# A change to a kernel

A Trainium2 kernel in raw Bass. Each change is traced through the code before it is run; then its result is given, and at the end why.

## The inputs

From the reference program:

~~~python
kernel_name = 'mk_sandwich_d1_jaxref_r8_e17496'
_drawn_inputs = setup_inputs
def setup_inputs(seed: int=0):
    np.random.seed(seed)
    _w = jnp.asarray
    def _L0_attn_setup():
        import math
        import jax, jax.numpy as jnp
        import numpy as np
        N_HEADS = 16
        D_EMBED = 128
        key = jax.random.key(seed)
        ks = jax.random.split(key, 5)
        b, l, d = (2, 256, D_EMBED)
        return {'x': jax.random.normal(ks[0], (b, l, d), dtype=jnp.float32), 'w_in': jax.random.normal(ks[1], (3 * d, d), dtype=jnp.float32) * 0.02, 'b_in': jax.random.normal(ks[2], (3 * d,), dtype=jnp.float32) * 0.02, 'w_out': jax.random.normal(ks[3], (d, d), dtype=jnp.float32) * 0.02, 'b_out': jax.random.normal(ks[4], (d,), dtype=jnp.float32) * 0.02}
    _L0_attn_in = _L0_attn_setup()
    def _L0_ffn_setup():
        import jax, jax.numpy as jnp
        import numpy as np
        E = 8
        K = 2
        D = 128
        H = 342
        B, S = (2, 256)
        def _moe_forward(x, centroid, Wg, bg, W1, b1, W2, b2):
            T = x.shape[0] * x.shape[1]
            xs = x.reshape(T, D)
            d2 = jnp.sum(xs * xs, axis=-1, keepdims=True) + jnp.sum(centroid * centroid, axis=-1)[None, :] - 2.0 * (xs @ centroid.T)
            dist = jnp.sqrt(jnp.maximum(d2, 1e-12))
            w, sel = jax.lax.top_k(dist, K)
            w = jax.nn.softmax(w.astype(jnp.float32), axis=1).astype(x.dtype)
            we = jnp.zeros((T, E), dtype=x.dtype).at[jnp.arange(T)[:, None], sel].add(w)
            out = jnp.zeros_like(xs)
            for e in range(E):
                h = jax.nn.silu(xs @ Wg[e] + bg[e]) * (xs @ W1[e] + b1[e])
                out = out + we[:, e:e + 1] * (h @ W2[e] + b2[e])
            return out.reshape(x.shape)
        key = jax.random.key(seed)
        ks = jax.random.split(key, 9)
        scale = 0.02
        return {'x': jax.random.normal(ks[0], (B, S, D), dtype=jnp.float32), 'centroid': jax.random.normal(ks[1], (E, D), dtype=jnp.float32), 'Wg': jax.random.normal(ks[2], (E, D, H), dtype=jnp.float32) * scale, 'bg': jnp.zeros((E, H), dtype=jnp.float32), 'W1': jax.random.normal(ks[3], (E, D, H), dtype=jnp.float32) * scale, 'b1': jnp.zeros((E, H), dtype=jnp.float32), 'W2': jax.random.normal(ks[4], (E, H, D), dtype=jnp.float32) * scale, 'b2': jnp.zeros((E, D), dtype=jnp.float32)}
    _L0_ffn_in = _L0_ffn_setup()
    _d = {'L0_attn_x': _L0_attn_in['x'], 'L0_attn_w_in': _L0_attn_in['w_in'], 'L0_attn_b_in': _L0_attn_in['b_in'], 'L0_attn_w_out': _L0_attn_in['w_out'], 'L0_attn_b_out': _L0_attn_in['b_out'], 'L0_ffn_centroid': _L0_ffn_in['centroid'], 'L0_ffn_Wg': _L0_ffn_in['Wg'], 'L0_ffn_bg': _L0_ffn_in['bg'], 'L0_ffn_W1': _L0_ffn_in['W1'], 'L0_ffn_b1': _L0_ffn_in['b1'], 'L0_ffn_W2': _L0_ffn_in['W2'], 'L0_ffn_b2': _L0_ffn_in['b2']}
    _x0 = _d['L0_attn_x']
    _d['L0_attn_x'] = jax.random.normal(jax.random.fold_in(jax.random.key(seed), 1), (8, 256, 128), dtype=_x0.dtype)
    del _x0
    return _d
def setup_inputs(seed=0):
    import zlib
    import numpy as np
    out = dict(_drawn_inputs(seed))
    spreads = {'L0_ffn_bg': (0.0, 0.293), 'L0_ffn_b1': (0.0, 0.282), 'L0_ffn_b2': (0.0, 0.1)}
    factors = {}
    for name, (base, spread) in spreads.items():
        noise = np.random.default_rng([zlib.crc32(name.encode()), seed]).standard_normal(out[name].shape)
        drawn = base * np.exp(spread * noise) if base else spread * noise
        out[name] = jnp.asarray(drawn.astype(out[name].dtype))
    for name, factor in factors.items():
        out[name] = (out[name] * factor).astype(out[name].dtype)
    return out
~~~

## The kernel

This version passes the check below. Parts that the changes do not touch are left out, as marked.

~~~python
import concourse.bass as bass
from concourse import mybir
from contextlib import ExitStack
def need(eng, sem, value):
    if isinstance(value, int) and value <= 0:
        return
    eng.wait_ge(sem, value)
def sandwich_layer(nc, x, w_qk, b_qk, w_v, b_v, w_o, b_o, cent, wg, bg, w1, b1, w2, b2, parts, head_rows,
                   ident_in, iota_in, out):
    fp32, fp32r, u32 = mybir.dt.float32, mybir.dt.float32r, mybir.dt.uint32
    ALU, ACT, AX = mybir.AluOpType, mybir.ActivationFunctionType, mybir.AxisListType
    NB, L, D = x.shape
    T = L // 128
    E, _, H = wg.shape
    HC = 3
    HP = H // HC
    NH = 16
    HD = D // NH
    G = 4
    NU = NH * T // 2
    QK = 2 * G
    SCALE = float(HD) ** -0.5
    EPS = 1e-5
    LAST = NB - 1
    X2T_AT, X2HI_AT, X2LO_AT, YW_AT = 3, 9, 10, (6, 8, 12)
    ctx = ExitStack()
    with ctx:
        def sb(name, shape, dt=fp32):
            return ctx.enter_context(nc.sbuf_tensor(name, shape, dt))
        def sem(name):
            return ctx.enter_context(nc.semaphore(name))
        ident = sb("ident", [128, 128])
        iota = sb("iota", [128, T, E])
        part_sel = sb("part_sel", [128, 4])
        head_sel = sb("head_sel", [128, 4])
        wqkv_raw = sb("wqkv_raw", [128, QK + 1, 128])
        wqkv_hi = sb("wqkv_hi", [128, QK + 1, 128], fp32r)
        wqkv_lo = sb("wqkv_lo", [128, QK + 1, 128], fp32r)
        bqk_raw = sb("bqk_raw", [128, QK])
        bqk_sb = sb("bqk_sb", [128, QK])
        bv_sb = sb("bv_sb", [128, D])
        wo_sb = sb("wo_sb", [128, D])
        bo_sb = sb("bo_sb", [128, D])
        cent_sb = sb("cent_sb", [128, E])
# ... lines 45 to 49 left out
        w_raw = [sb(f"w_raw{i}", [128, E, H]) for i in range(2)]
        w_hi = [sb(f"w_hi{i}", [128, E, H], fp32r) for i in range(2)]
        w_lo = [sb(f"w_lo{i}", [128, E, H], fp32r) for i in range(2)]
# ... lines 53 to 60 left out
        xn = sb("xn", [128, T, D])
        xnT_hi = sb("xnT_hi", [128, L], fp32r)
        xnT_lo = sb("xnT_lo", [128, L], fp32r)
        y_qk = sb("y_qk", [128, QK, L])
        y_sign = sb("y_sign", [128, QK, L], fp32r)
        qk_part = sb("qk_part", [128, QK, L], fp32r)
        q_head = sb("q_head", [128, G, 4, L], fp32r)
# ... lines 68 to 107 left out
        psum = ctx.enter_context(nc.psum_tensor("psum", [128, 8, 512], fp32))
        misc = [psum[:, 6, :], psum[:, 7, :]]
        def gu_bank(e):
            return psum[:, 3 * (e % 2):3 * (e % 2) + 3, :].rearrange("p a b -> p (a b)")
        UP_AT = (4, 5, 3)
        def score_bank(u):
            return psum[:, (0, 1, 3, 4)[u % 4], :]
        def y_bank(pair):
            return psum[:, 2 + 3 * (pair % 2), :]
        consts_in = sem("consts_in")
# ... lines 118 to 125 left out
        out_sent = sem("out_sent")
        fills = sem("fills")
        bqk_scaled = sem("bqk_scaled")
        cent_sq_done = sem("cent_sq_done")
        cent_ps_ready = sem("cent_ps_ready")
        cent_norm_done = sem("cent_norm_done")
        w_hi_done = sem("w_hi_done")
        w_lo_done = sem("w_lo_done")
# ... lines 134 to 142 left out
        cent_lo_done = sem("cent_lo_done")
        qk_ps = sem("qk_ps")
        qk_read = sem("qk_read")
        sign_ready = sem("sign_ready")
        part_ready = sem("part_ready")
        q_head_ready = sem("q_head_ready")
        v_ps = sem("v_ps")
        v_ready = sem("v_ready")
        scores_ready = sem("scores_ready")
        max_ready = sem("max_ready")
# ... lines 153 to 168 left out
        dot_read = sem("dot_read")
# ... lines 170 to 186 left out
        N_CONST, N_QK, N_PROJ, N_MOE, N_W2 = 3 * 16, 3 * 16, 4 * 16, 2 * 16, 2 * 16
        block = ctx.enter_context(nc.Block())
        def stages(eng, stage):
            stage(0, 0)
            stage(1, 1)
            with eng.Fori(1, NB // 2 - 1) as r:
                stage(2 * r, 0)
                stage(2 * r + 1, 1)
            for s in range(NB - 2, NB + 2):
                stage(s, s % 2)
        def kind(s):
            if not isinstance(s, int):
                return True, True, True
            return s < NB, 1 <= s <= NB, s >= 2
        @block.sync
        def _(sp):
            sp.dma_start(x_ln[:, 0, :, :], x[0].rearrange("(t p) d -> p t d", p=128)).then_inc(x_in[0], 16)
            sp.dma_start(ident[:, :], ident_in).then_inc(ident_in_sem, 16)
            sp.dma_start(wqkv_raw[:, 0:QK, :], w_qk).then_inc(qk_w_in, 16)
            sp.dma_start(wqkv_raw[:, QK, :], w_v).then_inc(qk_w_in, 16)
            sp.dma_start(bqk_raw[:, :], b_qk).then_inc(qk_w_in, 16)
            sp.dma_start(part_sel[:, :], parts).then_inc(consts_in, 16)
            sp.dma_start(head_sel[:, :], head_rows).then_inc(consts_in, 16)
            sp.dma_start(iota[:, :, :], iota_in).then_inc(consts_in, 16)
            sp.dma_start(bv_sb[:, :], b_v).then_inc(proj_w_in, 16)
            sp.dma_start(x_ln[:, 1, :, :], x[1].rearrange("(t p) d -> p t d", p=128)).then_inc(x_in[1], 16)
            sp.dma_start(x_res[:, :, :], x[0].rearrange("(t p) d -> p t d", p=128)).then_inc(res_in, 16)
            sp.dma_start(wo_sb[:, :], w_o).then_inc(proj_w_in, 16)
            sp.dma_start(bo_sb[:, :], b_o).then_inc(proj_w_in, 16)
            sp.dma_start(cent_sb[:, :], cent).then_inc(proj_w_in, 16)
            sp.dma_start(w_raw[0][:, :, :], wg.rearrange("e d h -> d e h")).then_inc(w_raw_in[0], 16)
            sp.dma_start(w_raw[1][:, :, :], w1.rearrange("e d h -> d e h")).then_inc(w_raw_in[1], 16)
            sp.dma_start(bg_sb[:, :, :], bg).then_inc(moe_b_in, 16)
            sp.dma_start(b1_sb[:, :, :], b1).then_inc(moe_b_in, 16)
            sp.dma_start(w2_sb[0:HP, :, :, :], w2.rearrange("e (c p) d -> p e c d", p=HP)).then_inc(moe_w2_in, 16)
            sp.dma_start(w2_sb[HP:HP + 1, :, 0, :], b2.rearrange("(a e) d -> a e d", a=1)).then_inc(moe_w2_in, 16)
            def load(b, par):
                need(sp, xn_ready, b - 1)
                sp.dma_start(x_ln[:, par, :, :],
                             x[bass.ds(b, 1), :, :].rearrange("b (t p) d -> p (b t) d", p=128)).then_inc(x_in[par], 16)
            def load_residual(b):
                need(sp, x1_ready, b)
                sp.dma_start(x_res[:, :, :],
                             x[bass.ds(b, 1), :, :].rearrange("b (t p) d -> p (b t) d", p=128)).then_inc(res_in, 16)
            def store(b, par):
                need(sp, out_ready, b + 1)
                sp.dma_start(out[bass.ds(b, 1), :, :].rearrange("b (t p) d -> p (b t) d", p=128),
                             out_sb[:, par, :, :]).then_inc(out_sent, 16)
            def turn(st, par):
                if not isinstance(st, int) or st <= LAST - 2:
                    load(st + 2, par)
                if not isinstance(st, int) or st >= 2:
                    store(st - 2, par)
                if not isinstance(st, int) or st < LAST:
                    if not isinstance(st, int):
                        sp.wait_ge(out_sent, 16 * (st - 1))
                    load_residual(st + 1)
            stages(sp, turn)
            sp.wait_ge(out_sent, 16 * NB)
        @block.tensor
        def _(pe):
            def transpose_rows(bank, rows, done):
                for t in range(T):
                    last = nc.tensor.transpose(bank[:, t * 128:(t + 1) * 128], rows[:, t, :], ident[:, :])
                last.then_inc(done, 1)
            def product(dst, sta_hi, sta_lo, mov_hi, mov_lo):
                nc.tensor.matmul(dst, sta_hi, mov_hi, start=True, stop=False)
                nc.tensor.matmul(dst, sta_hi, mov_lo, start=False, stop=False)
                return nc.tensor.matmul(dst, sta_lo, mov_hi, start=False, stop=True)
            def project_transpose(b):
                need(pe, xn_ready, b + 1)
                transpose_rows(misc[0], xn, xnT_ps)
            def project_qk(b, i):
                pe.wait_ge(qk_read, 8 * b + 2 * (i - 1)) if i >= 2 else None
                for n in range(2):
                    last = product(misc[i % 2][:, n * L:(n + 1) * L], wqkv_hi[:, 2 * i + n, :],
                                   wqkv_lo[:, 2 * i + n, :], xnT_hi[:, :], xnT_lo[:, :])
                last.then_inc(qk_ps, 1)
            def project_v(b):
                pe.wait_ge(qk_read, 8 * b + 6)
                for t in range(T):
                    rows = slice(t * 128, (t + 1) * 128)
                    last = product(misc[0][:, t * D:(t + 1) * D], xnT_hi[:, rows], xnT_lo[:, rows],
                                   wqkv_hi[:, QK, :], wqkv_lo[:, QK, :])
                last.then_inc(v_ps, 1)
            def scores(s, u):
                t, g, half = u // (2 * G), u // 2 % G, u % 2
                if u == 0:
                    pe.wait_ge(part_ready, 2 * s + 2)
                if t == 0 and half == 0:
                    pe.wait_ge(q_head_ready, G * s + g + 1)
                if u < 4:
                    need(pe, h_ready, E * (s - 2) + E - 1 + u // 2)
                else:
                    pe.wait_ge(exp_done, NU * s + u - 3)
                for n in range(2):
                    last = nc.tensor.matmul(score_bank(u)[:, n * L:(n + 1) * L],
                                            q_head[:, g, 2 * half + n, t * 128:(t + 1) * 128], qk_part[:, G + g, :],
                                            start=True, stop=True)
                last.then_inc(scores_ready, 1)
            def second_product(b, e):
                if e == 0:
# ... lines 289 to 301 left out
            def gate_up(b, e):
                if e < 2:
                    pe.wait_ge(exp_done, NU * (LAST + 1) if isinstance(b, int) and b == LAST
                               else NU * (b + 2) - 2 + 2 * e)
                    need(pe, y_w_ready, (E // 2) * b - 1 + e)
                if e == 0:
                    pe.wait_ge(x2_lo_ready, b + 1)
                if e >= 2:
                    pe.wait_ge(h_ready, E * b + e - 1)
                bank = gu_bank(e)
                for c in range(HC):
                    for m in range(2):
                        hi = w_hi[m][:, e, c * HP:(c + 1) * HP]
                        lo = w_lo[m][:, e, c * HP:(c + 1) * HP]
                        at = UP_AT[c] if m else c
                        dst = bank[0:HP, at * L:(at + 1) * L]
                        last = product(dst, hi, lo, x2_hi[:, :], x2_lo[:, :])
                last.then_inc(gu_ps, 1)
            def stage(s, par):
# ... lines 321 to 326 left out
                for e in range(E):
# ... lines 328 to 342 left out
                    if has_gu and e == 6:
                        pe.wait_ge(x2_lo_ready, s)
                        for t in range(T):
                            rows = slice(t * 128, (t + 1) * 128)
                            last = product(misc[1][:, t * E:(t + 1) * E], x2_hi[:, rows], x2_lo[:, rows],
                                           cent_hi[:, :], cent_lo[:, :])
                        last.then_inc(dot_ps, 1)
                if has_proj:
                    pe.wait_ge(xnT_lo_ready, s + 2)
                    project_qk(s + 1, 0)
                    need(pe, dot_read, s)
                    project_qk(s + 1, 1)
                if isinstance(s, int) and s == 1:
                    pe.wait_ge(w_lo_done, 2 * E)
                    pe.wait_ge(moe_w2_in, N_W2)
                for e in range(E):
                    if has_gu:
                        gate_up(s - 1, e)
                    if e == 0 and has_proj:
                        project_qk(s + 1, 2)
                    if e == 1 and has_proj:
                        project_qk(s + 1, 3)
                    if e == 2 and has_scores:
                        if has_proj:
                            pe.wait_ge(qk_read, 8 * (s + 1) + 8)
                        else:
                            pe.wait_ge(dot_read, s)
                        pe.wait_ge(opt_ready, s + 1)
                        transpose_rows(misc[1], opt, optT_ps)
                    if e == 3 and has_proj:
                        project_v(s + 1)
                    if e == 4 and has_scores:
                        pe.wait_ge(optT_ready, s + 1)
                        for t in range(T):
                            last = nc.tensor.matmul(misc[1][:, t * D:(t + 1) * D], optT[:, t * 128:(t + 1) * 128],
                                                    wo_sb[:, :], start=True, stop=True)
                        last.then_inc(attn_ps, 1)
            pe.wait_ge(ident_in_sem, 16)
            project_transpose(0)
# ... lines 382 to 389 left out
            pe.wait_ge(fills, 5)
            pe.wait_ge(qk_read, 8)
            nc.tensor.matmul(misc[1][:, 0:E], ones[:, :], cent_sq[:, :], start=True, stop=True).then_inc(cent_ps_ready, 1)
            stages(pe, stage)
        @block.scalar
        def _(act):
            def evacuate_xnT(b):
                act.wait_ge(xnT_ps, b + 1)
                need(act, v_ps, b)
                nc.scalar.activation(xnT_hi[:, :], misc[0][:, 0:L], ACT.Copy).then_inc(xnT_hi_ready, 1)
            def evacuate_qk(b, i):
                act.wait_ge(qk_ps, 4 * b + i + 1)
                if i == 0:
                    need(act, part_ready, 2 * b)
                for n in range(2):
                    g = 2 * i + n
                    nc.scalar.activation(y_qk[:, g, :], misc[i % 2][:, n * L:(n + 1) * L], ACT.Identity,
                                         bias=bqk_sb[:, g:g + 1], scale=SCALE if g < G else 1.0).then_inc(qk_read, 1)
            def exps(s, u):
                act.wait_ge(max_ready, NU * s + u + 1)
                if u == 0:
                    need(act, att_w_done, s)
                for n in range(2):
                    tile = score_bank(u)[:, n * L:(n + 1) * L]
                    last = nc.scalar.activation(tile, tile, ACT.Exp, bias=neg_max[:, u, n:n + 1],
                                                accum_out=row_sum[:, 2 * u + n:2 * u + n + 1])
                last.then_inc(exp_done, 1)
            def gate_silu(b, e):
                act.wait_ge(gu_ps, E * b + e + 1)
                if e >= 2:
                    act.wait_ge(h_ready, E * b + e - 1)
                else:
                    need(act, h_ready, E * b + e - 1)
                for c in range(HC):
                    nc.scalar.activation(silu[:, e % 2, c, :], gu_bank(e)[0:HP, c * L:(c + 1) * L], ACT.Silu,
                                                bias=bg_sb[:, e, c:c + 1]).then_inc(silu_done, 1)
            def stage(s, par):
# ... lines 427 to 429 left out
                if has_y:
                    act.wait_ge(delta_ready, s - 1)
                    nc.scalar.activation(e_delta[:, :], delta[:, par, :], ACT.Exp).then_inc(e_delta_ready, 1)
                for u in range(NU):
                    if has_scores:
                        exps(s, u)
                    if has_gu and u == X2HI_AT:
                        act.wait_ge(x2T_ps, s)
                        need(act, gu_ps, E * (s - 1))
                        nc.scalar.activation(x2_hi[:, :], misc[0][:, 0:L], ACT.Copy).then_inc(x2_hi_ready, 1)
                    if has_proj and u == 3:
                        evacuate_xnT(s + 1)
                if isinstance(s, int) and s == 1:
                    act.wait_ge(moe_b_in, N_MOE)
                nc.scalar.preload_act_table(ACT.Silu)
                if has_proj:
                    evacuate_qk(s + 1, 0)
                    evacuate_qk(s + 1, 1)
                for e in range(E):
                    if has_gu:
                        gate_silu(s - 1, e)
                    if e == 0 and has_proj:
                        evacuate_qk(s + 1, 2)
                    if e == 1 and has_proj:
                        evacuate_qk(s + 1, 3)
                    if e == 3 and has_scores:
                        act.wait_ge(optT_ps, s + 1)
                        need(act, attn_ps, s)
                        nc.scalar.activation(optT[:, :], misc[1][:, 0:L], ACT.Copy).then_inc(optT_ready, 1)
                if not isinstance(s, int) or s <= NB:
                    nc.scalar.preload_act_table(ACT.Exp)
            evacuate_xnT(0)
            act.wait_ge(bqk_scaled, 2)
            for i in range(QK // 2):
                evacuate_qk(0, i)
            stages(act, stage)
        @block.vector
        def _(dve):
            def ln_stats(k, src, b):
                step, n = ln_step[k], 5
                for t in range(T):
                    nc.vector.bn_stats(stats[k][:, t, :], src[:, t, :]).then_inc(step, 1)
                dve.wait_ge(step, n * b + 2)
                nc.vector.memset(spare[:, :], 0.0)
                for t in range(T):
                    nc.vector.bn_aggr(mean_var[k][:, t, :], stats[k][:, t, :]).then_inc(step, 1)
                dve.wait_ge(step, n * b + 4)
                nc.vector.tensor_scalar(var_eps[k][:, :], mean_var[k][:, :, 1], EPS, None, ALU.add).then_inc(step, 1)
            def ln_scale(k, dst, src, b, done):
                dve.wait_ge(ln_rstd[k], b + 1)
                for t in range(T):
                    last = nc.vector.tensor_scalar(dst[:, t, :], src[:, t, :], mean_var[k][:, t, 0:1],
                                                   rstd[k][:, t:t + 1], ALU.subtract, ALU.mult)
                last.then_inc(done, 1)
            def norm_input_stats(b, par):
                dve.wait_ge(x_in[par], 16 * ((b - par) // 2 + 1) if isinstance(b, int) else (b - par) * 8 + 16)
                ln_stats("in", x_ln[:, par, :, :], b)
            def norm_input(b, par):
                need(dve, xnT_ps, b)
                ln_scale("in", xn, x_ln[:, par, :, :], b, xn_ready)
            def split_qk(b, side):
                grp = slice(G * side, G * side + G)
                if side:
                    need(dve, scores_ready, NU * b)
                else:
                    need(dve, q_head_ready, G * b)
                dve.wait_ge(sign_ready, 2 * b + side + 1)
                nc.vector.scalar_tensor_tensor(qk_part[:, grp, :], y_qk[:, grp, :], part_sel[:, 2 * side:2 * side + 1],
                                               y_sign[:, grp, :].bitcast(fp32), ALU.mult, ALU.add).then_inc(part_ready, 1)
            def take_v(b):
                dve.wait_ge(v_ps, b + 1)
                need(dve, opt_ready, b)
                nc.vector.tensor_tensor(v_sb[:, :, :], misc[0][:, 0:T * D].rearrange("p (t d) -> p t d", t=T),
                                        bv_sb[:, :].unsqueeze(1).to_broadcast([128, T, D]), ALU.add).then_inc(v_ready, 1)
            def row_max(s, u):
                dve.wait_ge(scores_ready, NU * s + u + 1)
                nc.vector.tensor_reduce(neg_max[:, u, :], score_bank(u).rearrange("p (n m) -> p n m", n=2),
                                        AX.X, ALU.max, negate=True).then_inc(max_ready, 1)
            def weight_values(b):
                dve.wait_ge(exp_done, NU * (b + 1))
                nc.vector.reciprocal(rec_sum[:, :], row_sum[:, :]).then_inc(rec_done, 1)
                dve.wait_ge(rec_done, b + 1)
                nc.vector.tensor_tensor(att_w[:, :], row_sum[:, :], rec_sum[:, :], ALU.mult).then_inc(att_w_done, 1)
                dve.wait_ge(att_w_done, b + 1)
                dve.wait_ge(v_ready, b + 1)
                need(dve, optT_ps, b)
                nc.vector.tensor_tensor(opt[:, :, :].rearrange("p t (h d) -> p (t h) d", d=HD),
                                        v_sb[:, :, :].rearrange("p t (h d) -> p (t h) d", d=HD),
                                        att_w[:, :].unsqueeze(2).to_broadcast([128, T * NH, HD]),
                                        ALU.mult).then_inc(opt_ready, 1)
            def take_attn(b):
                dve.wait_ge(attn_ps, b + 1)
                nc.vector.tensor_tensor(attn[:, :, :], misc[1][:, 0:T * D].rearrange("p (t d) -> p t d", t=T),
                                        bo_sb[:, :].unsqueeze(1).to_broadcast([128, T, D]), ALU.add).then_inc(attn_ready, 1)
                dve.wait_ge(attn_ready, b + 1)
                ln_stats("attn", attn, b)
            def add_attn(b, par):
                ln_scale("attn", attn_n, attn, b, attn_n_ready)
                dve.wait_ge(attn_n_ready, b + 1)
                need(dve, out_ready, b - 1)
                dve.wait_ge(res_in, 16 * (b + 1))
                nc.vector.tensor_tensor(x1[:, par, :, :], x_res[:, :, :], attn_n[:, :, :], ALU.add).then_inc(x1_ready, 1)
            def mid_stats(b, par):
                dve.wait_ge(x1_ready, b + 1)
                ln_stats("mid", x1[:, par, :, :], b)
            def norm_mid(b, par):
                need(dve, x2T_ps, b)
                ln_scale("mid", x2, x1[:, par, :, :], b, x2_ready)
                dve.wait_ge(x2_ready, b + 1)
                need(dve, dist_step, 2 * b)
                for t in range(T):
                    last = nc.vector.scalar_tensor_tensor(x2_junk[:, t, :], x2[:, t, :], 1.0, x2[:, t, :],
                                                          ALU.mult, ALU.mult, accum_out=x2_norm[:, t:t + 1])
                last.then_inc(x2_norm_done, 1)
            def rest_of_x2(b):
                dve.wait_ge(x2_hi_ready, b + 1)
                nc.vector.tensor_tensor(x2_lo[:, :], misc[0][:, 0:L], x2_hi[:, :].bitcast(fp32), ALU.subtract)\
                    .then_inc(x2_lo_ready, 1)
            def rest_of_xnT(b):
                dve.wait_ge(xnT_hi_ready, b + 1)
                nc.vector.tensor_tensor(xnT_lo[:, :], misc[0][:, 0:L], xnT_hi[:, :].bitcast(fp32), ALU.subtract)\
                    .then_inc(xnT_lo_ready, 1)
            def square_distance(b):
                dve.wait_ge(dot_ps, b + 1)
                dve.wait_ge(x2_norm_done, b + 1)
                nc.vector.scalar_tensor_tensor(dot_d[:, :, :], misc[1][:, 0:T * E].rearrange("p (t e) -> p t e", t=T),
                                               -2.0, cent_norm[:, :, :], ALU.mult, ALU.add).then_inc(dot_read, 1)
                dve.wait_ge(dot_read, b + 1)
                nc.vector.tensor_tensor(dist_sum[:, :, :], dot_d[:, :, :],
                                        x2_norm[:, :].unsqueeze(2).to_broadcast([128, T, E]), ALU.add).then_inc(dist_step, 1)
                dve.wait_ge(dist_step, 2 * b + 1)
                nc.vector.tensor_scalar(dist_sq[:, :, :], dist_sum[:, :, :], 1e-12, None, ALU.max).then_inc(dist_step, 1)
            def route(b, par):
                dve.wait_ge(dist_ready, b + 1)
                nc.vector.memset(spare[:, :], 0.0)
                for t in range(T):
                    nc.vector.max(top[:, t, :], dist[:, t, :]).then_inc(route_step, 1)
                dve.wait_ge(route_step, 6 * b + 2)
                nc.vector.tensor_tensor(delta[:, par, :], top[:, :, 1], top[:, :, 0], ALU.subtract).then_inc(delta_ready, 1)
                for t in range(T):
                    nc.vector.max_index(top_idx[:, t, :], top[:, t, :], dist[:, t, :]).then_inc(route_step, 1)
                dve.wait_ge(route_step, 6 * b + 4)
                nc.vector.tensor_copy(top_idf[:, :, :], top_idx[:, :, 0:2]).then_inc(route_step, 1)
                dve.wait_ge(route_step, 6 * b + 5)
                for k in range(2):
                    last = nc.vector.tensor_tensor(pick[:, par, k, :, :], iota[:, :, :],
                                                   top_idf[:, :, k:k + 1].to_broadcast([128, T, E]), ALU.is_equal)
                last.then_inc(route_step, 1)
            def hidden(b, e):
                if e == 0:
                    need(dve, y_ps, (E // 2) * b)
                for c in range(HC):
                    dve.wait_ge(silu_done, (E * b + e) * HC + c + 1)
                    last = nc.vector.scalar_tensor_tensor(h_sb[0:HP, e, c, :],
                                                          gu_bank(e)[0:HP, UP_AT[c] * L:(UP_AT[c] + 1) * L],
                                                          b1_sb[:, e, c:c + 1], silu[:, e % 2, c, :], ALU.add, ALU.mult)
                last.then_inc(h_ready, 1)
            def weight_outputs(b, pair):
                dve.wait_ge(y_ps, (E // 2) * b + pair + 1)
                if pair == 0:
                    dve.wait_ge(we_ready, b + 1)
                if pair >= 2:
                    dve.wait_ge(acc_step, (E - 1) * b + 2 * pair - 3)
                nc.vector.tensor_tensor(y_w[:, pair % 2, :, :, :].rearrange("p a t d -> p (a t) d"),
                                        y_bank(pair).rearrange("p (a d) -> p a d", d=D),
                                        we[:, 2 * pair:2 * pair + 2, :].rearrange("p a t -> p (a t)").unsqueeze(2)
                                        .to_broadcast([128, 2 * T, D]),
                                        ALU.mult).then_inc(y_w_ready, 1)
            def finish_stats(b):
                dve.wait_ge(acc_step, (E - 1) * (b + 1))
                ln_stats("moe", acc[:, :].rearrange("p (t d) -> p t d", t=T), b)
            def finish_scale(b, par):
                need(dve, out_ready, b)
                ln_scale("moe", acc_n, acc[:, :].rearrange("p (t d) -> p t d", t=T), b, acc_n_ready)
            def stage(s, par):
# ... lines 605 to 607 left out
                for u in range(NU):
                    if has_scores and (u >= 2 or isinstance(s, int) and s == 0):
                        row_max(s, u)
                    if isinstance(s, int) and s == 0:
                        split_weights(u % 2, u // 2)
                    if has_gu and u == 3:
                        norm_mid(s - 1, 1 - par)
                    if has_proj and u == 5:
# ... lines 616 to 630 left out
                for e in range(E):
# ... lines 632 to 641 left out
                        finish_scale(s - 2, par)
                    if e == 2 and has_gu:
                        route(s - 1, 1 - par)
                    if e == 2 and has_proj:
                        split_qk(s + 1, 0)
                    if e == 3 and has_proj:
                        split_qk(s + 1, 1)
                    if e == 4 and has_proj:
                        take_v(s + 1)
                    if e == 5 and has_scores:
                        take_attn(s)
                    if e == 6 and has_scores:
                        add_attn(s, par)
                    if e == 7 and has_scores:
                        mid_stats(s, par)
            def split_weights(m, e):
                if e == 0:
                    dve.wait_ge(w_raw_in[m], 16)
                nc.vector.tensor_copy(w_hi[m][:, e, :], w_raw[m][:, e, :]).then_inc(w_hi_done, 1)
                dve.wait_ge(w_hi_done, 2 * e + m + 1)
                nc.vector.tensor_tensor(w_lo[m][:, e, :], w_raw[m][:, e, :], w_hi[m][:, e, :].bitcast(fp32),
                                        ALU.subtract).then_inc(w_lo_done, 1)
            norm_input_stats(0, 0)
            norm_input(0, 0)
            norm_input_stats(1, 1)
            dve.wait_ge(qk_w_in, N_QK)
            half = (QK + 1) // 2
            for n, grp in enumerate((slice(0, half), slice(half, QK + 1))):
                nc.vector.tensor_copy(wqkv_hi[:, grp, :], wqkv_raw[:, grp, :]).then_inc(wqkv_hi_done, 1)
                dve.wait_ge(wqkv_hi_done, n + 1)
                nc.vector.tensor_tensor(wqkv_lo[:, grp, :], wqkv_raw[:, grp, :], wqkv_hi[:, grp, :].bitcast(fp32),
                                        ALU.subtract).then_inc(wqkv_lo_done, 1)
                if n == 0:
                    rest_of_xnT(0)
                    nc.vector.tensor_scalar(bqk_sb[:, 0:G], bqk_raw[:, 0:G], SCALE, None, ALU.mult).then_inc(bqk_scaled, 1)
                    nc.vector.tensor_copy(bqk_sb[:, G:QK], bqk_raw[:, G:QK]).then_inc(bqk_scaled, 1)
            norm_input(1, 1)
            dve.wait_ge(proj_w_in, N_PROJ)
            nc.vector.tensor_tensor(cent_sq[:, :], cent_sb[:, :], cent_sb[:, :], ALU.mult).then_inc(cent_sq_done, 1)
            nc.vector.tensor_copy(cent_hi[:, :], cent_sb[:, :]).then_inc(cent_hi_done, 1)
            dve.wait_ge(cent_hi_done, 1)
            nc.vector.tensor_tensor(cent_lo[:, :], cent_sb[:, :], cent_hi[:, :].bitcast(fp32), ALU.subtract)\
                .then_inc(cent_lo_done, 1)
            dve.wait_ge(consts_in, N_CONST)
            split_qk(0, 0)
            split_qk(0, 1)
            take_v(0)
            dve.wait_ge(cent_ps_ready, 1)
            for t in range(T):
                nc.vector.tensor_copy(cent_norm[:, t, :], misc[1][:, 0:E]).then_inc(cent_norm_done, 1)
            stages(dve, stage)
        @block.gpsimd
        def _(pool):
            def ln_root(k, b):
                pool.wait_ge(ln_step[k], 5 * b + 5)
                nc.gpsimd.tensor_tensor(rstd[k][:, :], var_eps[k][:, :], rsqrt_pow[:, :], ALU.pow).then_inc(ln_rstd[k], 1)
            def mask_heads(b, g):
                pool.wait_ge(part_ready, 2 * b + 1)
                if g == 0:
                    need(pool, scores_ready, NU * b)
                nc.gpsimd.tensor_tensor(q_head[:, g, :, :],
                                        qk_part[:, g, :].bitcast(fp32).unsqueeze(1).to_broadcast([128, 4, L]),
                                        head_sel[:, :].unsqueeze(2).to_broadcast([128, 4, L]),
                                        ALU.mult).then_inc(q_head_ready, 1)
            def sign_qk(b, side):
                pool.wait_ge(qk_read, 8 * b + 4 * (side + 1))
                need(pool, part_ready, 2 * b)
                grp = slice(G * side, G * side + G)
                nc.gpsimd.tensor_tensor(y_sign[:, grp, :], y_qk[:, grp, :],
                                        part_sel[:, 2 * side + 1:2 * side + 2].unsqueeze(2)
                                        .to_broadcast([128, G, L]), ALU.mult).then_inc(sign_ready, 1)
            def expert_weights(b, par):
                pool.wait_ge(e_delta_ready, b + 1)
                nc.gpsimd.tensor_tensor(den[:, :], e_delta[:, :], ones[:, 0:T], ALU.add).then_inc(we_step, 1)
                pool.wait_ge(we_step, 4 * b + 1)
                nc.gpsimd.tensor_tensor(w_top[:, 0, :], den[:, :], minus_one[:, :], ALU.pow).then_inc(we_step, 1)
                pool.wait_ge(we_step, 4 * b + 2)
                nc.gpsimd.tensor_tensor(w_top[:, 1, :], e_delta[:, :], w_top[:, 0, :], ALU.mult).then_inc(we_step, 1)
                pool.wait_ge(we_step, 4 * b + 3)
                pool.wait_ge(route_step, 6 * b + 6)
                for k in range(2):
                    last = nc.gpsimd.tensor_tensor(w_pick[:, k, :, :], pick[:, par, k, :, :],
                                                   w_top[:, k, :].unsqueeze(2).to_broadcast([128, T, E]), ALU.mult)
                last.then_inc(we_step, 1)
                pool.wait_ge(we_step, 4 * b + 4)
                nc.gpsimd.tensor_tensor(we[:, :, :].rearrange("p e t -> p t e"), w_pick[:, 0, :, :],
                                        w_pick[:, 1, :, :], ALU.add).then_inc(we_ready, 1)
            def add_moe(b, par):
                pool.wait_ge(acc_n_ready, b + 1)
                if isinstance(b, int):
                    need(pool, out_sent, 16 * b)
                nc.gpsimd.tensor_tensor(out_sb[:, par, :, :], x1[:, par, :, :], acc_n[:, :, :], ALU.add)\
                    .then_inc(out_ready, 1)
            def accumulate(b, pair):
                pool.wait_ge(y_w_ready, (E // 2) * b + pair + 1)
                ya = [y_w[:, pair % 2, a, :, :].rearrange("p t d -> p (t d)") for a in range(2)]
                if pair == 0:
                    nc.gpsimd.tensor_tensor(acc[:, :], ya[0], ya[1], ALU.add).then_inc(acc_step, 1)
                else:
                    for a in range(2):
                        pool.wait_ge(acc_step, (E - 1) * b + 2 * pair - 1 + a)
                        nc.gpsimd.tensor_tensor(acc[:, :], acc[:, :], ya[a], ALU.add).then_inc(acc_step, 1)
            def stage(s, par):
# ... lines 745 to 753 left out
                if has_gu:
                    pool.wait_ge(dist_step, 2 * s)
                    nc.gpsimd.tensor_tensor(dist[:, :, :], dist_sq[:, :, :], half_pow[:, :, :], ALU.pow)\
                        .then_inc(dist_ready, 1)
                if has_y:
                    ln_root("moe", s - 2)
                if has_proj:
                    sign_qk(s + 1, 0)
                if has_y:
                    add_moe(s - 2, par)
                if has_proj:
                    sign_qk(s + 1, 1)
                    for g in range(G - 1):
                        mask_heads(s + 1, g)
                if has_scores:
# ... lines 769 to 771 left out
                if has_scores:
                    ln_root("mid", s)
            nc.gpsimd.memset(rsqrt_pow[:, :], -0.5).then_inc(fills, 1)
            nc.gpsimd.memset(half_pow[:, :, :], 0.5).then_inc(fills, 1)
            nc.gpsimd.memset(ones[:, :], 1.0).then_inc(fills, 1)
            nc.gpsimd.memset(h_sb[:, :, 0, :], 1.0).then_inc(fills, 1)
            nc.gpsimd.memset(minus_one[:, :], -1.0).then_inc(fills, 1)
            pool.wait_ge(fills, 5)
            ln_root("in", 0)
            ln_root("in", 1)
            pool.wait_ge(consts_in, N_CONST)
            sign_qk(0, 0)
            sign_qk(0, 1)
            for g in range(G):
                mask_heads(0, g)
            stages(pool, stage)
def kernel(L0_attn_x, L0_attn_w_in, L0_attn_b_in, L0_attn_w_out, L0_attn_b_out, L0_ffn_centroid, L0_ffn_Wg, L0_ffn_bg,
           L0_ffn_W1, L0_ffn_b1, L0_ffn_W2, L0_ffn_b2):
    import numpy as np
    import concourse.bacc as bacc
    from concourse.bass_utils import run_bass_kernel_spmd
    def arr(a):
        return np.ascontiguousarray(a)
    d, heads, experts = 128, 16, 8
    hd = d // heads
    w_in, b_in = arr(L0_attn_w_in), arr(L0_attn_b_in)
    rows = [[(4 * g + i) * 3 * hd + side * hd + k for i in range(4) for p in range(4) for k in range(hd)]
            for side in range(2) for g in range(heads // 4)]
    v_rows = [h * 3 * hd + 2 * hd + k for h in range(heads) for k in range(hd)]
    part = (np.arange(128) // hd) % 4
    lo = np.stack([part // 2, part % 2], 0)
    parts = np.stack([lo[0], 1 - 2 * lo[0], lo[1], 1 - 2 * lo[1]], 1).astype(np.float32)
    head_rows = (np.arange(128)[:, None] // 32 == np.arange(4)[None, :]).astype(np.float32)
    iota = np.tile(np.arange(experts, dtype=np.float32), (128, 2, 1))
    def chunks(bias):
        return arr(arr(bias).reshape(experts, 3, -1).transpose(2, 0, 1))
    arrays = {
        "x": arr(L0_attn_x),
        "w_qk": arr(w_in[np.array(rows)].transpose(2, 0, 1)),
        "b_qk": arr(b_in[np.array(rows)].T),
        "w_v": arr(w_in[np.array(v_rows)].T),
        "b_v": arr(np.tile(b_in[np.array(v_rows)], (128, 1))),
        "w_o": arr(arr(L0_attn_w_out).T),
        "b_o": arr(np.tile(arr(L0_attn_b_out), (128, 1))),
        "cent": arr(arr(L0_ffn_centroid).T),
        "wg": arr(L0_ffn_Wg), "bg": chunks(L0_ffn_bg), "w1": arr(L0_ffn_W1), "b1": chunks(L0_ffn_b1),
        "w2": arr(L0_ffn_W2), "b2": arr(L0_ffn_b2),
        "parts": parts, "head_rows": head_rows, "ident": np.eye(128, dtype=np.float32), "iota": iota,
    }
    nc = bacc.Bacc("TRN2", target_bir_lowering=False, num_devices=1)
    aps = [nc.dram_tensor(f"in_{n}", a.shape, mybir.dt.from_np(a.dtype), kind="ExternalInput").ap() for n, a in arrays.items()]
    out = nc.dram_tensor("out", arrays["x"].shape, mybir.dt.float32, kind="ExternalOutput").ap()
    sandwich_layer(nc, *aps, out)
    return run_bass_kernel_spmd(nc, [{f"in_{n}": a for n, a in arrays.items()}], core_ids=[0]).results[0]["out"]
~~~

## The check

Each version is built for the chip and then run in the instruction-level simulator with its race detector on. The run must end, and the outputs must be finite and agree with the reference within bounds. A version can fail by a data race, a semaphore race, a deadlock, NaN or inf, wrong values, a read of memory that it has not written, or a refusal by the build. The simulator fills memory that was never written with NaN and refuses most reads of bytes that still belong to an earlier tile.

## Change 1, to the kernel above

~~~diff
--- before.py
+++ after.py
@@ -38,6 +38,8 @@
         wqkv_lo = sb("wqkv_lo", [128, QK + 1, 128], fp32r)
         bqk_raw = sb("bqk_raw", [128, QK])
         bqk_sb = sb("bqk_sb", [128, QK])
+        bqk_part = sb("bqk_part", [128, 2, QK])
+        scale_part = sb("scale_part", [128, 4])
         bv_sb = sb("bv_sb", [128, D])
         wo_sb = sb("wo_sb", [128, D])
         bo_sb = sb("bo_sb", [128, D])
@@ -61,7 +63,7 @@
         xn = sb("xn", [128, T, D])
         xnT_hi = sb("xnT_hi", [128, L], fp32r)
         xnT_lo = sb("xnT_lo", [128, L], fp32r)
-        y_qk = sb("y_qk", [128, QK, L])
+        y_rest = sb("y_rest", [128, QK, L])
         y_sign = sb("y_sign", [128, QK, L], fp32r)
         qk_part = sb("qk_part", [128, QK, L], fp32r)
         q_head = sb("q_head", [128, G, 4, L], fp32r)
@@ -126,6 +128,7 @@
         out_sent = sem("out_sent")
         fills = sem("fills")
         bqk_scaled = sem("bqk_scaled")
+        bqk_part_done = sem("bqk_part_done")
         cent_sq_done = sem("cent_sq_done")
         cent_ps_ready = sem("cent_ps_ready")
         cent_norm_done = sem("cent_norm_done")
@@ -143,9 +146,9 @@
         cent_lo_done = sem("cent_lo_done")
         qk_ps = sem("qk_ps")
         qk_read = sem("qk_read")
-        sign_ready = sem("sign_ready")
         part_ready = sem("part_ready")
         q_head_ready = sem("q_head_ready")
+        first_masks_ready = sem("first_masks_ready")
         v_ps = sem("v_ps")
         v_ready = sem("v_ready")
         scores_ready = sem("scores_ready")
@@ -274,7 +277,10 @@
                 if u == 0:
                     pe.wait_ge(part_ready, 2 * s + 2)
                 if t == 0 and half == 0:
-                    pe.wait_ge(q_head_ready, G * s + g + 1)
+                    if isinstance(s, int) and s == 0 and g == 0:
+                        pe.wait_ge(first_masks_ready, 1)
+                    else:
+                        pe.wait_ge(q_head_ready, G * s + g)
                 if u < 4:
                     need(pe, h_ready, E * (s - 2) + E - 1 + u // 2)
                 else:
@@ -350,8 +356,6 @@
                 if has_proj:
                     pe.wait_ge(xnT_lo_ready, s + 2)
                     project_qk(s + 1, 0)
-                    need(pe, dot_read, s)
-                    project_qk(s + 1, 1)
                 if isinstance(s, int) and s == 1:
                     pe.wait_ge(w_lo_done, 2 * E)
                     pe.wait_ge(moe_w2_in, N_W2)
@@ -359,8 +363,10 @@
                     if has_gu:
                         gate_up(s - 1, e)
                     if e == 0 and has_proj:
+                        need(pe, dot_read, s)
+                        project_qk(s + 1, 1)
+                    if e == 1 and has_proj:
                         project_qk(s + 1, 2)
-                    if e == 1 and has_proj:
                         project_qk(s + 1, 3)
                     if e == 2 and has_scores:
                         if has_proj:
@@ -403,8 +409,11 @@
                     need(act, part_ready, 2 * b)
                 for n in range(2):
                     g = 2 * i + n
-                    nc.scalar.activation(y_qk[:, g, :], misc[i % 2][:, n * L:(n + 1) * L], ACT.Identity,
-                                         bias=bqk_sb[:, g:g + 1], scale=SCALE if g < G else 1.0).then_inc(qk_read, 1)
+                    for k, dst in enumerate((y_rest, y_sign)):
+                        col = 2 * (g // G) + k
+                        last = nc.scalar.activation(dst[:, g, :], misc[i % 2][:, n * L:(n + 1) * L], ACT.Identity,
+                                                    bias=bqk_part[:, k, g:g + 1], scale=scale_part[:, col:col + 1])
+                last.then_inc(qk_read, 2)
             def exps(s, u):
                 act.wait_ge(max_ready, NU * s + u + 1)
                 if u == 0:
@@ -444,14 +453,11 @@
                 nc.scalar.preload_act_table(ACT.Silu)
                 if has_proj:
                     evacuate_qk(s + 1, 0)
-                    evacuate_qk(s + 1, 1)
                 for e in range(E):
                     if has_gu:
                         gate_silu(s - 1, e)
-                    if e == 0 and has_proj:
-                        evacuate_qk(s + 1, 2)
-                    if e == 1 and has_proj:
-                        evacuate_qk(s + 1, 3)
+                    if e < 3 and has_proj:
+                        evacuate_qk(s + 1, e + 1)
                     if e == 3 and has_scores:
                         act.wait_ge(optT_ps, s + 1)
                         need(act, attn_ps, s)
@@ -459,9 +465,14 @@
                 if not isinstance(s, int) or s <= NB:
                     nc.scalar.preload_act_table(ACT.Exp)
             evacuate_xnT(0)
-            act.wait_ge(bqk_scaled, 2)
+            act.wait_ge(bqk_part_done, 1)
             for i in range(QK // 2):
                 evacuate_qk(0, i)
+            act.wait_ge(part_ready, 1)
+            for j in range(4):
+                last = nc.scalar.activation(q_head[:, 0, j, :], qk_part[:, 0, :].bitcast(fp32), ACT.Copy,
+                                            scale=head_sel[:, j:j + 1])
+            last.then_inc(first_masks_ready, 1)
             stages(act, stage)
         @block.vector
         def _(dve):
@@ -487,15 +498,6 @@
             def norm_input(b, par):
                 need(dve, xnT_ps, b)
                 ln_scale("in", xn, x_ln[:, par, :, :], b, xn_ready)
-            def split_qk(b, side):
-                grp = slice(G * side, G * side + G)
-                if side:
-                    need(dve, scores_ready, NU * b)
-                else:
-                    need(dve, q_head_ready, G * b)
-                dve.wait_ge(sign_ready, 2 * b + side + 1)
-                nc.vector.scalar_tensor_tensor(qk_part[:, grp, :], y_qk[:, grp, :], part_sel[:, 2 * side:2 * side + 1],
-                                               y_sign[:, grp, :].bitcast(fp32), ALU.mult, ALU.add).then_inc(part_ready, 1)
             def take_v(b):
                 dve.wait_ge(v_ps, b + 1)
                 need(dve, opt_ready, b)
@@ -609,7 +611,7 @@
                     if has_scores and (u >= 2 or isinstance(s, int) and s == 0):
                         row_max(s, u)
                     if isinstance(s, int) and s == 0:
-                        split_weights(u % 2, u // 2)
+                        round_weights(u % 2, u // 2)
                     if has_gu and u == 3:
                         norm_mid(s - 1, 1 - par)
                     if has_proj and u == 5:
@@ -642,10 +644,6 @@
                         finish_scale(s - 2, par)
                     if e == 2 and has_gu:
                         route(s - 1, 1 - par)
-                    if e == 2 and has_proj:
-                        split_qk(s + 1, 0)
-                    if e == 3 and has_proj:
-                        split_qk(s + 1, 1)
                     if e == 4 and has_proj:
                         take_v(s + 1)
                     if e == 5 and has_scores:
@@ -654,27 +652,35 @@
                         add_attn(s, par)
                     if e == 7 and has_scores:
                         mid_stats(s, par)
-            def split_weights(m, e):
+            def round_weights(m, e):
                 if e == 0:
                     dve.wait_ge(w_raw_in[m], 16)
                 nc.vector.tensor_copy(w_hi[m][:, e, :], w_raw[m][:, e, :]).then_inc(w_hi_done, 1)
-                dve.wait_ge(w_hi_done, 2 * e + m + 1)
-                nc.vector.tensor_tensor(w_lo[m][:, e, :], w_raw[m][:, e, :], w_hi[m][:, e, :].bitcast(fp32),
-                                        ALU.subtract).then_inc(w_lo_done, 1)
             norm_input_stats(0, 0)
-            norm_input(0, 0)
-            norm_input_stats(1, 1)
             dve.wait_ge(qk_w_in, N_QK)
             half = (QK + 1) // 2
             for n, grp in enumerate((slice(0, half), slice(half, QK + 1))):
                 nc.vector.tensor_copy(wqkv_hi[:, grp, :], wqkv_raw[:, grp, :]).then_inc(wqkv_hi_done, 1)
+                if n == 0:
+                    norm_input(0, 0)
                 dve.wait_ge(wqkv_hi_done, n + 1)
                 nc.vector.tensor_tensor(wqkv_lo[:, grp, :], wqkv_raw[:, grp, :], wqkv_hi[:, grp, :].bitcast(fp32),
                                         ALU.subtract).then_inc(wqkv_lo_done, 1)
                 if n == 0:
                     rest_of_xnT(0)
+                    dve.wait_ge(consts_in, N_CONST)
                     nc.vector.tensor_scalar(bqk_sb[:, 0:G], bqk_raw[:, 0:G], SCALE, None, ALU.mult).then_inc(bqk_scaled, 1)
                     nc.vector.tensor_copy(bqk_sb[:, G:QK], bqk_raw[:, G:QK]).then_inc(bqk_scaled, 1)
+                    nc.vector.tensor_scalar(scale_part[:, 0:2], part_sel[:, 0:2], SCALE, None, ALU.mult)
+                    nc.vector.tensor_copy(scale_part[:, 2:4], part_sel[:, 2:4])
+                    dve.wait_ge(bqk_scaled, 2)
+                    for k in range(2):
+                        for side in range(2):
+                            grp_k = slice(G * side, G * side + G)
+                            last = nc.vector.tensor_scalar(bqk_part[:, k, grp_k], bqk_sb[:, grp_k],
+                                                           part_sel[:, 2 * side + k:2 * side + k + 1], None, ALU.mult)
+                    last.then_inc(bqk_part_done, 1)
+            norm_input_stats(1, 1)
             norm_input(1, 1)
             dve.wait_ge(proj_w_in, N_PROJ)
             nc.vector.tensor_tensor(cent_sq[:, :], cent_sb[:, :], cent_sb[:, :], ALU.mult).then_inc(cent_sq_done, 1)
@@ -682,9 +688,6 @@
             dve.wait_ge(cent_hi_done, 1)
             nc.vector.tensor_tensor(cent_lo[:, :], cent_sb[:, :], cent_hi[:, :].bitcast(fp32), ALU.subtract)\
                 .then_inc(cent_lo_done, 1)
-            dve.wait_ge(consts_in, N_CONST)
-            split_qk(0, 0)
-            split_qk(0, 1)
             take_v(0)
             dve.wait_ge(cent_ps_ready, 1)
             for t in range(T):
@@ -703,13 +706,13 @@
                                         qk_part[:, g, :].bitcast(fp32).unsqueeze(1).to_broadcast([128, 4, L]),
                                         head_sel[:, :].unsqueeze(2).to_broadcast([128, 4, L]),
                                         ALU.mult).then_inc(q_head_ready, 1)
-            def sign_qk(b, side):
+            def add_parts(b, side):
+                if side:
+                    need(pool, scores_ready, NU * b)
                 pool.wait_ge(qk_read, 8 * b + 4 * (side + 1))
-                need(pool, part_ready, 2 * b)
                 grp = slice(G * side, G * side + G)
-                nc.gpsimd.tensor_tensor(y_sign[:, grp, :], y_qk[:, grp, :],
-                                        part_sel[:, 2 * side + 1:2 * side + 2].unsqueeze(2)
-                                        .to_broadcast([128, G, L]), ALU.mult).then_inc(sign_ready, 1)
+                nc.gpsimd.tensor_tensor(qk_part[:, grp, :], y_rest[:, grp, :], y_sign[:, grp, :].bitcast(fp32),
+                                        ALU.add).then_inc(part_ready, 1)
             def expert_weights(b, par):
                 pool.wait_ge(e_delta_ready, b + 1)
                 nc.gpsimd.tensor_tensor(den[:, :], e_delta[:, :], ones[:, 0:T], ALU.add).then_inc(we_step, 1)
@@ -758,11 +761,11 @@
                 if has_y:
                     ln_root("moe", s - 2)
                 if has_proj:
-                    sign_qk(s + 1, 0)
+                    add_parts(s + 1, 0)
                 if has_y:
                     add_moe(s - 2, par)
                 if has_proj:
-                    sign_qk(s + 1, 1)
+                    add_parts(s + 1, 1)
                     for g in range(G - 1):
                         mask_heads(s + 1, g)
                 if has_scores:
@@ -780,10 +783,15 @@
             ln_root("in", 0)
             ln_root("in", 1)
             pool.wait_ge(consts_in, N_CONST)
-            sign_qk(0, 0)
-            sign_qk(0, 1)
-            for g in range(G):
+            add_parts(0, 0)
+            add_parts(0, 1)
+            for g in range(1, G):
                 mask_heads(0, g)
+            for e in range(E):
+                for m in range(2):
+                    pool.wait_ge(w_hi_done, 2 * e + m + 1)
+                    nc.gpsimd.tensor_tensor(w_lo[m][:, e, :], w_raw[m][:, e, :], w_hi[m][:, e, :].bitcast(fp32),
+                                            ALU.subtract).then_inc(w_lo_done, 1)
             stages(pool, stage)
 def kernel(L0_attn_x, L0_attn_w_in, L0_attn_b_in, L0_attn_w_out, L0_attn_b_out, L0_ffn_centroid, L0_ffn_Wg, L0_ffn_bg,
            L0_ffn_W1, L0_ffn_b1, L0_ffn_W2, L0_ffn_b2):
~~~

### Trace

1. Diff in order.
 - New SBUF tiles: `bqk_part` [128,2,8], `scale_part` [128,4]. `y_qk` is renamed `y_rest`.
 - Semaphores: `bqk_part_done` and `first_masks_ready` added, `sign_ready` removed.
 - PE `scores`: `first_masks_ready` at s=0, g=0, else `q_head_ready >= G*s+g`.
 - PE stage: `project_qk(s+1,1)` moves behind `gate_up(s-1,0)`; parts 2 and 3 sit behind `gate_up(s-1,1)`.
 - ACT: four activations per `evacuate_qk`, then one `then_inc(qk_read, 2)`; parts 1 to 3 run at e=0..2; the masks of group 0 of batch 0 are made in the prologue.
 - DVE: `split_qk` goes, `split_weights` becomes `round_weights`, and the prologue is reordered.
 - Pool: `add_parts` writes `qk_part` and increments `part_ready`; the prologue masks groups 1..3 and computes all 16 `w_lo` slices.

2. Arithmetic of the split. Before, y = SCALE·q + bias, y_sign = round(y·(1-2lo)), and qk_part = y·lo + y_sign. That gives round(y) for lo=0 and y-round(y) for lo=1. Now `col = 2 * (g // G) + k` picks scale_part 0/1 for q and 2/3 for k. The q columns are multiplied by SCALE and the k columns are copied. `bqk_part[:, k, grp_k]` multiplies `bqk_sb`, already scaled for q, by `part_sel[2*side+k]`. For lo=1, ACT forms fma(x,s,b) and fma(x,-s,-b), which are exact negatives, because the Trainium skill's ScalarE page states one fused multiply-add with a single rounding. For lo=0, y_rest is zero. The values match.

3. Is `scale_part` complete when ACT reads it? Its two writers carry no increment, but they precede on DVE the tensor_scalar carrying `last.then_inc(bqk_part_done, 1)`. PSUM notes in the Trainium skill call the VectorE queue strict FIFO, and that later instruction's completion is what is signalled. `bqk_part` reads `bqk_sb` only behind `dve.wait_ge(bqk_scaled, 2)`. `part_sel` is covered by the moved `dve.wait_ge(consts_in, N_CONST)`. No unwritten read.

4. Operands. Identity takes [128,1] bias and scale columns, and Copy takes `head_sel[:, j:j + 1]` as scale; pointer scales are an ACTIVATE feature. Nothing shown excludes Copy with one. Pool's `add_parts` touches SBUF only. An increment of 2 on a compute instruction departs from the usual 1. Is that refused? The Trainium skill's key constraints name 1 for compute semaphores, yet no printed check rejects 2. This stays a small build risk.

5. `qk_read` counts. Four parts at 2 give 8 per batch. `project_qk(b,2)` waits 8b+2 (part 0 evacuated), part 3 waits 8b+4, `project_v` 8b+6, the opt transpose 8(s+1)+8, and `add_parts` 8b+4 and 8b+8. Each threshold means the same parts as before.

6. Removed waits of `split_qk`: `scores_ready NU*b`, `q_head_ready G*b`, `sign_ready`. The first returns in `add_parts` for side 1, where PE reads `qk_part[:, G+g]`. The q side is read by the Pool masks and, once, by ACT. For b=1, `add_parts(1,0)` waits `qk_read >= 12`. ACT reaches it after the first masks and after `exps(0,15)`, which follow PE scores that waited `q_head_ready >= 3`. So mask(0,3) and ACT's read have both finished. For later s the chain mask(s,3), scores(s), exps(s), evacuation of s+1 is the same.

7. `y_rest` and `y_sign` reuse. ACT writes batch b after `need(act, part_ready, 2 * b)`, and both additions of b-1 increment that. At b=1 the value is 2. Ordered.

8. `q_head_ready`. The prologue gives 3. s=0: g=1,2,3 wait 1,2,3. s=1: g=0 waits 4, reached by mask(1,0) as 3+1. g=3 waits 7. The mask of group G-1 in the steady stages is in left-out lines. ACT's write of group 0 precedes PE through `first_masks_ready`, and mask(1,0) overwrites it only after `scores_ready >= 16`. Closed.

9. PE/ACT order at a middle stage. PE: qk0, gate_up 0, qk1, gate_up 1, qk2, qk3, gate_up 2, opt transposes. ACT: evac 0, silu 0, evac 1, silu 1, evac 2, silu 2, evac 3. qk3 needs evac 1, which needs silu 0, whose gate_up 0 is already issued. The opt transpose needs evac 3 behind silu 2; gate_up 2 is issued earlier and needs only `hidden(b,0)`. At s=0 there are no gates and the sequence runs straight. At the last stages `has_proj` is false, and the transpose waits `dot_read`. No cycle.

10. Pool against that order. `add_parts(s+1,0)` waits for evac 1, hence gate_up(s-1,0), hence `y_w_ready 4(s-1)-1` and `exp_done`. `ln_root("moe", s-2)` precedes it on Pool and requires the finished accumulation of s-2, so those pairs are past. `dist` is past too, so DVE `route` is not held. `add_parts(s+1,1)` needs evac 3, and DVE's `hidden(b,0)` needs nothing later on Pool. `add_attn` needs `out_ready` from `add_moe(s-2)`, which stands before `add_parts(s+1,1)`. Fine.

11. Prologue. Pool waits in `ln_root("in",1)` for `ln_step` 10; DVE gives it after the weight loop, whose only cross-engine needs are DMA, `ln_root("in",0)` and the transpose chain. ACT's `part_ready 1` follows from Pool afterwards. Does moving `norm_input_stats(1,1)` overwrite live statistics? It still follows `norm_input(0,0)`, which waited `ln_rstd` 1 and read `rstd`, and before `bn_aggr` overwrites `mean_var` DVE waits `ln_step` 7, raised by a `bn_stats` issued behind those reads.

12. `w_lo` on Pool. `w_hi_done` reaches 16 during DVE stage 0, order 2e+m+1, matching u%2 and u//2. `w_raw` is covered through DVE's wait on its DMA. PE waits `w_lo_done, 2 * E` at s=1, total 16. The Pool prologue now blocks until DVE reaches u=15 of stage 0. Could DVE need stage-0 Pool work before that? The printed `row_max(0,u)` needs scores, whose own waits need only the prologue additions and masks, and exps. If `norm_input(2,0)` sat inside the u loop it would wait for `ln_rstd` from Pool stage 0 and close a cycle. The DVE lines 616 to 630 and Pool lines 745 to 753 are left out, so this is not decided. Printed lines show no such wait.

13. Space: 64 + 16 bytes per partition are added, too little to matter. The names `y_qk`, `sign_ready`, `split_weights` and `split_qk` have no remaining printed use.

14. Weighing: no certain fault appears. The riskiest new access is Pool overwriting the q side of `qk_part`, closed by `pool.wait_ge(qk_read, 8 * b + 4 * (side + 1))`. Residual risks are the Pool prologue block on `w_hi_done` against unseen DVE lines, and the increment of 2. The printed code points to a pass.

Verdict before the run: it passes the check (chance of passing: 77 in 100).

### Result

The version passed the check.

## Why change 1 passed

A near version failed with a semaphore race:

~~~text
SemaphoreRace: PE (I-197) waits for semaphore $139 q_head_ready >= 1, which can be met by Activation (I-2256) (incremented it to 1) and also by Pool (I-4654) (incremented it to 2), Pool (I-4656) (incremented it to 3), Pool (I-4658) (incremented it to 4): on hardware the wait may pass after either.
~~~

From that version to this one:

~~~diff
--- before.py
+++ after.py
@@ -149,4 +149,5 @@
         part_ready = sem("part_ready")
         q_head_ready = sem("q_head_ready")
+        first_masks_ready = sem("first_masks_ready")
         v_ps = sem("v_ps")
         v_ready = sem("v_ready")
@@ -277,5 +278,8 @@
                     pe.wait_ge(part_ready, 2 * s + 2)
                 if t == 0 and half == 0:
-                    pe.wait_ge(q_head_ready, G * s + g + 1)
+                    if isinstance(s, int) and s == 0 and g == 0:
+                        pe.wait_ge(first_masks_ready, 1)
+                    else:
+                        pe.wait_ge(q_head_ready, G * s + g)
                 if u < 4:
                     need(pe, h_ready, E * (s - 2) + E - 1 + u // 2)
@@ -469,5 +473,5 @@
                 last = nc.scalar.activation(q_head[:, 0, j, :], qk_part[:, 0, :].bitcast(fp32), ACT.Copy,
                                             scale=head_sel[:, j:j + 1])
-            last.then_inc(q_head_ready, 1)
+            last.then_inc(first_masks_ready, 1)
             stages(act, stage)
         @block.vector
~~~

The fragile place is the first score group of batch 0. Its masks moved to ACT, while groups 1 to 3 stay on Pool. Both engines depend on `part_ready`, but nothing orders Pool's masks after ACT's.

The line that keeps PE right is `pe.wait_ge(first_masks_ready, 1)` for `s == 0 and g == 0`. Only ACT increments that semaphore, once, on the last of the four masks. `q_head_ready` then belongs to Pool alone: 3 after the prologue, so the waits at stage 0 are 1, 2, 3 for g = 1, 2, 3. At stage 1 they are 4 to 7, hence the threshold `G * s + g`.

The near version had ACT's `last.then_inc(q_head_ready, 1)` and the wait `G * s + g + 1`. The message names PE (I-197) waiting for `q_head_ready >= 1`, reachable by Activation (I-2256) and also by Pool (I-4654, I-4656, I-4658). If Pool came first, PE could read group 0 of `q_head` before ACT wrote it (not run).

The rule comes from the message: an increment that a wait does not count, but that could meet it in place of one that it counts, must be ordered after the wait or after the increments that it counts, since a count does not say who made it.

The trace in hindsight. The forecast was right. Step 8 decided it: three Pool increments in the prologue, a separate ACT semaphore for group 0, and waits 4 and 7 at stage 1 all recount correctly. It did not spell out that one shared counter would race, which is what the near version shows.

Step 12 left open whether unseen DVE lines wait on Pool's stage 0 while Pool waits for `w_hi_done`. The finished run settles that no such cycle stops it. Step 8 leaves group G-1 of the steady stages, and step 6's "the chain mask(s,3)" relies on it, in left-out lines. Step 4's doubt about `then_inc(qk_read, 2)` is settled for the build and simulator only. The key constraints that step 4 cites give 1 for compute semaphores, and the chip was not run.

To carry over. When part of one producer's work moves to a second engine, check every wait on the old semaphore: if the two engines' increments are unordered, a low threshold can be met by the wrong one. If the moved work gets its own semaphore, recount the old thresholds for the increments that remain.
